# A change to a kernel

A Trainium2 kernel in raw Bass. Each change is traced through the code before it is run; then its result is given, and at the end why.

## The inputs

From the reference program:

~~~python
kernel_name = 'mk_adj_preln_d1_adj_512_c4a3c4'
_drawn_inputs = setup_inputs
def setup_inputs(seed: int = 0):
    np.random.seed(seed)
    _w = jnp.asarray
    def _rec_inputs():
        import jax
        import jax.numpy as jnp
        _gk = jax.random.key(seed)
        x = -0.0005963 + 1.001 * jax.random.normal(jax.random.fold_in(_gk, 1), (6144, 512), jnp.float32)
        _a = jax.random.bernoulli(jax.random.fold_in(_gk, 2), 0.00520833, (6144, 6144))
        _a = jnp.logical_or(_a, jnp.swapaxes(_a, -1, -2))
        _a = jnp.logical_or(_a, jnp.eye(6144, dtype=bool))
        adj = _a.astype(jnp.int32)
        return x, adj
    x, adj = _rec_inputs()
    def _L0_gnn_setup():
        import jax, jax.numpy as jnp
        import numpy as np
        N = 6144
        IN_FEATS = 512
        OUT_FEATS = 64
        NHEADS = 8
        ALPHA = 0.2
        NEG_BIG = -9000000000000000.0
        key = jax.random.key(seed)
        k_x, k_adj, k_w, k_a1, k_a2 = jax.random.split(key, 5)
        x = jax.random.normal(k_x, (N, IN_FEATS), dtype=jnp.float32)
        adj = jax.random.randint(k_adj, (N, N), 0, 2, dtype=jnp.int32)
        gain = 1.414
        bw = gain * np.sqrt(6.0 / (IN_FEATS + OUT_FEATS))
        W = jax.random.uniform(k_w, (NHEADS, IN_FEATS, OUT_FEATS), jnp.float32, -bw, bw)
        ba = gain * np.sqrt(6.0 / (OUT_FEATS + 1))
        a1 = jax.random.uniform(k_a1, (NHEADS, OUT_FEATS), jnp.float32, -ba, ba)
        a2 = jax.random.uniform(k_a2, (NHEADS, OUT_FEATS), jnp.float32, -ba, ba)
        return {'x': x, 'adj': adj, 'W': W, 'a1': a1, 'a2': a2}
    _L0_gnn_all = _L0_gnn_setup()
    _L0_gnn_in = {k: v for k, v in _L0_gnn_all.items() if k in ('W', 'a1', 'a2', )}
    del _L0_gnn_all
    return {
        "x": x,
        "adj": adj,
        "L0_gnn_W": _L0_gnn_in["W"],
        "L0_gnn_a1": _L0_gnn_in["a1"],
        "L0_gnn_a2": _L0_gnn_in["a2"],
    }
def setup_inputs(seed=0):
    import zlib
    import numpy as np
    out = dict(_drawn_inputs(seed))
    spreads = {}
    factors = {}
    for name, (base, spread) in spreads.items():
        noise = np.random.default_rng([zlib.crc32(name.encode()), seed]).standard_normal(out[name].shape)
        drawn = base * np.exp(spread * noise) if base else spread * noise
        out[name] = jnp.asarray(drawn.astype(out[name].dtype))
    for name, factor in factors.items():
        out[name] = (out[name] * factor).astype(out[name].dtype)
    return out
~~~

## The kernel

This version passes the check below. Parts that the changes do not touch are left out, as marked.

~~~python
import concourse.bass as bass
from concourse import mybir
from contextlib import ExitStack
def gat_kernel(nc, x, adj, w, a1, a2, out):
    dt = mybir.dt
    f32, f16, bf16, f8, i32, i16, u8, i8 = (dt.float32, dt.float16, dt.bfloat16, dt.float8e5, dt.int32,
                                           dt.int16, dt.uint8, dt.int8)
    ALU = mybir.AluOpType
    ACT = mybir.ActivationFunctionType
    AX = mybir.AxisListType
    N, D = x.shape
    H, _, F = w.shape
    P = 128
    KC = D // P
    HF = H * F
    FE = F + 1
    NU = N // (2 * P)
    NT = 2 * NU
    BT = 8
    NB = NT // BT
    BN = BT * P
    NS = NB * H
    UG = 8
    G = NU // UG
    RING = 4
    PART = 2 * 2 * 2 * FE
    CH = 4
    AC = CH * 2 * P
    NAC = N // AC
# ... lines 30 to 36 stand in the diff
    x_tiles = x.rearrange("(u j e) d -> u j e d", j=P, e=2)
    adj_tiles = adj.rearrange("(u j e) m -> u e j m", j=P, e=2)
    xb_tiles = x.rearrange("(b u j e) d -> b j u e d", u=BT // 2, j=P, e=2)
    out_tiles = out.rearrange("(b u j e) d -> b j u e d", u=BT // 2, j=P, e=2)
    with ExitStack() as ctx:
        def sb(name, shape, dtype):
            return ctx.enter_context(nc.sbuf_tensor(name, shape, dtype))
        def sem(name):
            return ctx.enter_context(nc.semaphore(name))
        def carve(region, at, shape, dtype, size):
            n = size
            for s in shape:
                n *= s
            piece = region[:, at:at + n].bitcast(dtype)
            if len(shape) > 1:
                names = "abcdef"[:len(shape)]
                piece = piece.rearrange(f"p ({' '.join(names)}) -> p {' '.join(names)}",
                                        **dict(zip(names, shape)))
            return piece, at + n
        AT_BYTES = 2 * NU * BN * 2
        arena = sb("arena", [P, AT_BYTES // 2 + NT * H * FE * 4], u8)
        adj_t, ring_at = carve(arena, 0, (2 * NU, BN), i16, 2)
        adj_t32, _ = carve(arena, 0, (2 * NU, BN // 2), i32, 4)
        hx, _ = carve(arena, AT_BYTES // 2, (NT, H, FE), f32, 4)
        parts, ring_at = carve(arena, ring_at, (2, CH, 2, 2, 2 * FE), f16, 2)
        s1b, ring_at = carve(arena, ring_at, (2, BN), f32, 4)
        cmp8, _ = carve(arena, ring_at, (RING, BN, 2), u8, 1)
        cmps, _ = carve(arena, ring_at, (RING, BN, 2), i8, 1)
        cmp32, ring_at = carve(arena, ring_at, (RING, BN // 2), i32, 4)
        b8, _ = carve(arena, ring_at, (RING, BN, 2), f8, 1)
        b32, ring_at = carve(arena, ring_at, (RING, BN // 2), i32, 4)
        c8, _ = carve(arena, ring_at, (RING, BN, 2), f8, 1)
        c32, ring_at = carve(arena, ring_at, (RING, BN // 2), i32, 4)
        sums, ring_at = carve(arena, ring_at, (BT, 2, FE), f32, 4)
        assert ring_at <= AT_BYTES // 2 + NT * H * FE * 4
        adj_in = sb("adj_in", [P, 2, AC], i32)
        mask = sb("mask", [P, N], u8)
        mask_units = mask[:, :].bitcast(bf16)
        neg_s2 = sb("neg_s2", [P, NT, H], f32)
        pattern = sb("pattern", [P, NU * H * 4], u8)
        pattern8 = pattern[:, :].bitcast(f8).rearrange("p (u h r e) -> p r e u h", h=H, r=2, e=2)
        pattern32 = pattern[:, :].bitcast(i32)
        coef = sb("coef", [P, H, NT, 2], f32)
        h_sum = sb("h_sum", [P, H, FE], f32)
        em = sb("em", [P, NT, H], f32)
        fm = sb("fm", [P, NT, H], f32)
        zero_col = sb("zero_col", [P, 1], f32)
        scratch = sb("scratch", [P, SCRATCH], u8)
        at = 0
        s_all, at = carve(scratch, at, (NT, 2 * H), f32, 4)
        h_colsum, at = carve(scratch, at, (HF,), f32, 4)
        keep = at
        xin, at = carve(scratch, at, (2, 2, D), f32, 4)
        w_sq, _ = carve(scratch, at, (KC, HF), f32, 4)
        hn_t, at = carve(scratch, at, (2, KC, 2, P), f32, 4)
        w_sb, at = carve(scratch, at, (KC, HF), f32, 4)
        v_sb, at = carve(scratch, at, (KC, 2 * H), f32, 4)
        assert at <= SCRATCH
        a_b, _ = carve(scratch, keep, (2, HF), f32, 4)
        wa, _ = carve(scratch, keep + 4096, (2, HF), f32, 4)
        at = keep
        temps = []
# ... lines 99 to 105 stand in the diff
        wsum, at4 = carve(scratch, at4, (BT, FE), f32, 4)
        fill, at4 = carve(scratch, at4, (BT, FE), f32, 4)
        att, at4 = carve(scratch, at4, (BT, F), f32, 4)
        attneg, at4 = carve(scratch, at4, (BT, F), f32, 4)
        attexp, at4 = carve(scratch, at4, (BT, F), f32, 4)
        empty, at4 = carve(scratch, at4, (BT,), f32, 4)
        inverse, at4 = carve(scratch, at4, (BT,), f32, 4)
        assert at4 <= SCRATCH
        ident = sb("ident", [P, P], f32)
        ones = ident
        small = sb("small", [P, 96], f32)
        stats = small[:, 0:12].rearrange("p (e s) -> p e s", e=2)
# ... lines 118 to 124 stand in the diff
        def own(engine, kind):
            engine.sem_inc(passed[kind], 1)
        def within(value, count):
            return nc.s_assert_within(value, 0, count - 1, skip_runtime_bounds_check_because=(
                "a shift of a loop's index, whose range is fixed, rounds down"))
        def halved(tile, count):
            return within(tile >> 1, count)
        def block_of(step):
            return within(step >> (H.bit_length() - 1), NB)
        def mask_chunk(slot, chunk):
            return nc.vector.tensor_scalar(mask[:, bass.ts(chunk, AC)], adj_in[:, slot, :], 0.0, float(TOP),
                                           ALU.is_gt, ALU.mult)
        def transpose_mask(sp, pairs, columns):
            return sp.dma_start_transpose(adj_t[:, pairs, columns].bitcast(bf16), mask_units)
        with ExitStack() as c1:
# ... lines 140 to 151 left out
            hnt_psum = sem1("hnt_psum")
            hnt_dve = sem1("hnt_dve")
            hnt_act = sem1("hnt_act")
            h_psum = sem1("h_psum")
            h_copied = sem1("h_copied")
            s_psum = sem1("s_psum")
            s_copied = sem1("s_copied")
            st_psum = sem1("st_psum")
            st_copied = sem1("st_copied")
            st_stored = [sem1(f"st_stored{k}") for k in range(2)]
            colsum_done = sem1("colsum_done")
            adj1_ready = [sem1(f"adj1_ready{k}") for k in range(2)]
# ... lines 164 to 169 stand in the diff
            def _(sp):
                for c in range(KC):
                    sp.dma_start(w_sb[:, c, :].rearrange("p (h f) -> p h f", f=F),
                                 w[:, c * P:(c + 1) * P, :].rearrange("h p f -> p h f")).then_inc(loaded, 16)
                sp.dma_start(a_b[:, 0, :], a1.rearrange("h f -> (h f)").partition_broadcast(P)).then_inc(loaded, 16)
                sp.dma_start(a_b[:, 1, :], a2.rearrange("h f -> (h f)").partition_broadcast(P)).then_inc(loaded, 16)
                sp.wait_ge(wa_summed, 2 * KC)
                with sp.Fori(0, NU // PI) as i:
# ... lines 178 to 183 stand in the diff
                            sp.wait_ge(mask1_ready, 2 + NAC * (2 * i + 1))
                            own(nc.sync, "sp")
                            transpose_mask(nc.sync, slice(0, NU), bass.ds(2 * i * P, P)).then_inc(tile1_moved, 16)
                        for _, c, q in unit_chunks(i, k):
                            sp.wait_ge(mask1_ready, q + 1)
                            sp.dma_start(adj_in[:, c % 2], adj_tiles[bass.ds(i, 1), k // 3, :, c * AC:(c + 1) * AC]
                                         .rearrange("u j m -> (u j) m")).then_inc(adj1_ready[c % 2], 16)
                    sp.wait_ge(mask1_ready, 2 + NAC * (2 * i + 2))
                    own(nc.sync, "sp")
                    transpose_mask(nc.sync, slice(0, NU), bass.ds((2 * i + 1) * P, P)).then_inc(tile1_moved, 16)
                for c in range(NAC):
                    sp.wait_ge(mask1_ready, NAC * BT + c + 1)
                    sp.dma_start(adj_in[:, c % 2], adj_tiles[BT // 2, BT % 2, :, c * AC:(c + 1) * AC]).then_inc(
                        adj1_ready[c % 2], 16)
            @block.gpsimd
            def _(pool):
                nc.gpsimd.memset(ident[:], 0.0).then_inc(setup, 1)
                pool.wait_ge(setup, 1)
                nc.gpsimd.affine_select(out=ident[:], in_=ident[:], compare_op=ALU.not_equal, fill=1.0, base=0,
                                        pattern=[[-1, P]], channel_multiplier=1).then_inc(consts, 1)
                nc.gpsimd.memset(hx[:, :, :, F:FE], 1.0).then_inc(consts, 1)
                nc.gpsimd.memset(h_colsum, 0.0).then_inc(colsum_done, 1)
                colsum = h_colsum.rearrange("p (h f) -> p h f", f=F)
                with pool.Fori(0, NU // PI) as i:
                    for k in range(PI):
                        n = PI * i + k
                        for e in range(2):
                            pool.wait_ge(h_copied, 2 + 2 * n + e + 1)
                            pool.wait_ge(colsum_done, 2 * n + e + 1)
                            nc.gpsimd.tensor_tensor(colsum, colsum, hx[:, bass.ds(2 * n + e, 1), :, 0:F].rearrange(
                                "p t h f -> p (t h) f"), ALU.add).then_inc(colsum_done, 1)
            @block.vector
            def _(dve):
                nc.vector.sem_inc(mask1_ready, 2)
                nc.vector.sem_inc(hnt_dve, 1)
                nc.vector.sem_inc(s_copied, 1)
                nc.vector.sem_inc(tile1_moved, 16)
                nc.vector.memset(zero_col[:], 0.0).then_inc(consts, 1)
                dve.wait_ge(loaded, 16 * (KC + 2))
                for c in range(KC):
                    for a in range(2):
# ... lines 225 to 227 left out
                        nc.vector.tensor_tensor(wa[:, a, :], w_sb[:, c, :], a_b[:, a, :], ALU.mult).then_inc(
                            wa_ready, 1)
                        dve.wait_ge(wa_ready, m + 1)
                        nc.vector.tensor_reduce(v_sb[:, c, a * H:(a + 1) * H], wa[:, a, :].rearrange(
                            "p (h f) -> p h f", f=F), AX.X, ALU.add).then_inc(wa_summed, 1)
                def statistics(i, k):
                    n = PI * i + k
                    dve.wait_ge(x_ready[k % 2], 16 * (PI // 2 * i + k // 2 + 1))
                    for e in range(2):
                        nc.vector.bn_stats(stats[:, e, :], xin[:, k % 2, e, :]).then_inc(stat_steps, 1)
                    for e in range(2):
                        dve.wait_ge(stat_steps, 5 * n + 1 + e)
                        own(nc.vector, "dve")
                        nc.vector.bn_aggr(mv[:, e, :], stats[:, e, :]).then_inc(stat_steps, 1)
                    dve.wait_ge(stat_steps, 5 * n + 4)
                    nc.vector.tensor_scalar(sd, mv[:, :, 1], EPS, None, ALU.add).then_inc(stat_steps, 1)
                    dve.wait_ge(sd_ready, n + 1)
                    nc.vector.reciprocal(rstd, sd).then_inc(norm_ready, 1)
# ... lines 246 to 268 stand in the diff
                    mask_chunk(c % 2, c).then_inc(mask1_ready, 1)
            @block.scalar
            def _(act):
                nc.scalar.sem_inc(hnt_act, 1)
                nc.scalar.sem_inc(h_copied, 2)
                nc.scalar.sem_inc(st_copied, 1)
                for k in range(2):
                    nc.scalar.sem_inc(st_stored[k], 16)
                act.wait_ge(consts, 3)
                def normalise(i, k):
                    n = PI * i + k
                    act.wait_ge(stat_steps, 5 * n + 5)
                    nc.scalar.activation(sd, sd, ACT.Sqrt, bias=zero_col[:, 0:1]).then_inc(sd_ready, 1)
                    act.wait_ge(norm_ready, 2 * n + 2)
# ... lines 283 to 315 stand in the diff
                    n = PI * i + k
                    for e in range(2):
                        pe.wait_ge(hn_ready, 2 * n + e + 1)
                        pe.wait_ge(hnt_act if e else hnt_dve, n + 1)
                        for c in range(KC):
# ... lines 321 to 353 stand in the diff
            partial = sem2("partial")
            reduced = sem2("reduced")
            shifted = sem2("shifted")
            exps = sem2("exps")
            lengths = sem2("lengths")
            bounded = sem2("bounded")
# ... lines 360 to 362 left out
            s1_all = s_all[:, :, 0:H]
            s2_all = s_all[:, :, H:2 * H]
            e_exp, f_exp, tgt, pow2, inv2 = temps
            def over_tiles(col):
                return col[:, None, :].broadcast_to([P, NT, H])
            @block.tensor
            def _(pe):
                pe.wait_ge(partial, 3)
                for c in range(KC):
                    last = nc.tensor.matmul(bank[1][:, :], ones[:, :], w_sq[:, c, :], start=(c == 0),
                                            stop=(c == KC - 1))
                last.then_inc(sums_psum, 1)
                nc.tensor.matmul(bank[0][:, :], ones[:, :], h_colsum, start=True, stop=True).then_inc(sums_psum, 1)
            @block.gpsimd
            def _(pool):
                pool.wait_ge(partial, 1)
                nc.gpsimd.partition_all_reduce(m2, m2p, P, bass.bass_isa.ReduceOp.max).then_inc(reduced, 1)
# ... lines 380 to 395 left out
            def _(dve):
# ... lines 397 to 403 left out
                nc.vector.tensor_tensor(w_sq, w_sb, w_sb, ALU.mult).then_inc(partial, 1)
                nc.vector.memset(ones[:, :], 1.0).then_inc(partial, 1)
                nc.vector.tensor_scalar(neg_s2[:, :, :], s2_all, -1.0, None, ALU.mult)
                dve.wait_ge(sums_psum, 1)
                nc.vector.tensor_reduce(h_bound, bank[1][:, :].rearrange("p (h f) -> p h f", f=F), AX.X,
                                        ALU.max).then_inc(lengths, 1)
                dve.wait_ge(reduced, 1)
                nc.vector.tensor_tensor(e_exp, s2_all, over_tiles(m2), ALU.subtract).then_inc(shifted, 1)
                step(nc.vector.tensor_tensor(tgt, s1_all, over_tiles(m2), ALU.add))
                nc.vector.tensor_scalar(pow2, tgt, 1.0 - SLOPE, 0.0, ALU.mult, ALU.min).then_inc(shifted, 1)
                nc.vector.tensor_scalar(inv2, tgt, SLOPE - 1.0, 0.0, ALU.mult, ALU.min).then_inc(shifted, 1)
# ... lines 415 to 417 left out
                step(nc.vector.tensor_scalar(cscale, cscale, 8192.0, None, ALU.mult))
                dve.wait_ge(exps, 4)
                nc.vector.tensor_tensor(fm[:, :, :], f_exp, over_tiles(cscale), ALU.mult)
                step(nc.vector.tensor_scalar(e_exp, e_exp, 32768.0, None, ALU.mult))
# ... lines 422 to 425 left out
                step(nc.vector.tensor_tensor(e_exp, e_exp, inv2, ALU.mult))
                nc.vector.tensor_tensor(em[:, :, :], e_exp, over_tiles(cscale), ALU.mult)
# ... lines 428 to 432 left out
                nc.vector.memset(h_sum[:, :, F:FE], float(N))
                nc.vector.tensor_copy(h_sum[:, :, 0:F], bank[0][:, :].rearrange("p (h f) -> p h f", f=F))
        with ExitStack() as c3:
            def sem3(name):
                return c3.enter_context(nc.semaphore(name))
            scaled_ready = [sem3("e_scaled"), sem3("f_scaled")]
            high_ready = [sem3("e_high"), sem3("f_high")]
            low_ready = [sem3("e_low"), sem3("f_low")]
            parts_stored = [sem3(f"parts_stored{k}") for k in range(2)]
            block = c3.enter_context(nc.Block())
            def factor(of, u):
                return of[:, bass.ds(2 * u, 2), :, None].broadcast_to([P, 2, H, FE])
            def part(slot, which, low):
# ... lines 446 to 470 stand in the diff
                    nc.scalar.sem_inc(parts_stored[k], 16)
                with act.Fori(0, NU // 2) as i:
# ... lines 473 to 488 stand in the diff
                    sp.wait_ge(parts_stored[k], 16 * (NU // 2 + 1))
        s1_ready = sem("s1_ready")
        parts_ready = [sem(f"parts_ready{j}") for j in range(2)]
        adj_ready = [sem(f"adj_ready{j}") for j in range(2)]
        mask_ready = sem("mask_ready")
        tile_moved = sem("tile_moved")
        cmp_act = sem("cmp_act")
        cmp_dve = sem("cmp_dve")
        b_ready = sem("b_ready")
        c_ready = sem("c_ready")
        pair_done = sem("pair_done")
        sums_ready = sem("sums_ready")
# ... lines 501 to 504 left out
        exp_ready = sem("exp_ready")
        pool_steps = sem("pool_steps")
        res_loaded = sem("res_loaded")
        res_stored = sem("res_stored")
        block = ctx.enter_context(nc.Block())
        PD0 = 2 * CH
# ... lines 511 to 516 stand in the diff
            return 2 * (k + 1) - sum(d <= k for d in DVE_CMP)
        def dve_count(k):
            return sum(d <= k for d in DVE_CMP)
        @block.sync
        def _(sp):
            sp.dma_start(s1b[:, 0, :], s1t_dram[0, 0:BN].partition_broadcast(P)).then_inc(s1_ready, 16)
            def step(s, with_adj, moves, with_s1):
                if with_s1:
                    sp.wait_ge(c_ready, RING + NU * s)
                    sp.wait_ge(s1_ready, 16 * (s + 1))
                    own(nc.sync, "sp")
                    nxt = s + 1
                    sp.dma_start(s1b[:, bass.ds(nxt & 1, 1), :].rearrange("p a n -> p (a n)"),
                                 s1t_dram[bass.ds(nxt & (H - 1), 1), bass.ds(block_of(nxt) * BN, BN)].rearrange(
                                     "a n -> (a n)").partition_broadcast(P)).then_inc(s1_ready, 16)
                def group(g):
                    for j in range(2):
                        sp.wait_ge(pair_done, UG * (G * s + g) + CH * j + CH)
                        own(nc.sync, "sp")
                        sp.dma_start(parts[:, j].rearrange("p u e x c -> p u (e x c)"),
                                     parts_dram[bass.ds(s & (H - 1), 1), bass.ds(UG * g + CH * j, CH)].rearrange(
                                         "h u p c -> p (h u) c")).then_inc(parts_ready[j], 16)
                        if with_adj:
                            sp.wait_ge(mask_ready, NAC + NAC * s + 2 * g + j - 1)
                            own(nc.sync, "sp")
                            tile = s + BT + 1
                            sp.dma_start(adj_in[:, j], adj_tiles[bass.ds(halved(tile, NT // 2), 1),
                                         bass.ds(tile & 1, 1), :, bass.ds((2 * g + j) * AC, AC)].rearrange(
                                             "u e j m -> (u e j) m")).then_inc(adj_ready[j], 16)
                group(0)
                if moves:
                    sp.wait_ge(mask_ready, NAC * (s + 1))
                    sp.wait_ge(c_ready, RING + NU * s)
                    own(nc.sync, "sp")
                    half = (block_of(s) + 1) & 1
                    transpose_mask(nc.sync, bass.ds(half * NU, NU), bass.ds((s & (BT - 1)) * P, P)).then_inc(
                        tile_moved, 16)
                with sp.Fori(1, G) as g:
                    group(g)
            with sp.Fori(0, MASKED) as s:
                step(s, True, True, True)
            step(MASKED, False, True, True)
            with sp.Fori(MOVED, NS - 1) as s:
# ... lines 560 to 562 left out
        def _(act):
            def compare(s, g, k):
                act.wait_ge(c_ready, NU * s + UG * g + k + 1)
                for e in range(2):
                    if e == 0 or k not in DVE_CMP:
                        nc.scalar.activation(
                            cmps[:, k % RING, :, e], s1b[:, bass.ds(s & 1, 1), :].rearrange("p a n -> p (a n)"),
                            ACT.Sign, bias=neg_s2[:, bass.ds((UG * g + k) * 2 + e, 1), bass.ds(s & (H - 1), 1)]
                            .rearrange("p a b -> p (a b)"), scale=-1.0).then_inc(cmp_act, 1)
# ... lines 572 to 574 left out
            def step(s):
                act.wait_ge(s1_ready, 16 * (s + 1))
                with act.Fori(0, G) as g:
                    for k in range(UG):
                        compare(s, g, k)
            step(0)
            with act.Fori(1, NS) as s:
                step(s)
                exponent(s)
            exponent(NS)
        @block.vector
        def _(dve):
            nc.vector.sem_inc(c_ready, RING)
# ... lines 588 to 601 stand in the diff
                half = block_of(s) & 1
                adjacency = adj_t32[:, bass.ds(half * NU + UG * g + k, 1), :].rearrange("p a n -> p (a n)")
                nc.vector.scalar_tensor_tensor(
# ... lines 605 to 610 stand in the diff
            def take_sums(s):
                dve.wait_ge(pair_done, PD0 + NU * s)
                dve.wait_ge(sums_taken, s)
                for t in range(BT):
                    nc.vector.tensor_reduce(sums[:, t], bank[t][:, 0:2 * HALF].rearrange(
                        "p (x l f) -> p x f l", x=2, l=2), AX.X, ALU.add).then_inc(sums_ready, 1)
            def invert(n):
                dve.wait_ge(wsum_ready, n)
                nc.vector.reciprocal(inverse, wsum[:, :, F]).then_inc(inverse_ready, 1)
            def next_mask(s, g, j):
                dve.wait_ge(adj_ready[j], 16 * (G * s + g + 1))
                dve.wait_ge(tile_moved, 16 * (s + 2))
                mask_chunk(j, 2 * g + j).then_inc(mask_ready, 1)
            def step(s, masks, moved, before):
                dve.wait_ge(s1_ready, 16 * (s + 1))
                dve.wait_ge(tile_moved, 16 * (moved + 1))
                for k in range(UG):
                    pair(s, 0, k)
                    if k == 2 and before:
# ... lines 630 to 632 left out
                if before:
                    invert(s)
                with dve.Fori(1, G) as g:
                    for k in range(UG):
# ... lines 637 to 640 left out
            with dve.Fori(1, MASKED) as s:
                step(s, True, s, True)
            step(MASKED, False, MASKED, True)
            with dve.Fori(MOVED, NS) as s:
                step(s, False, MOVED, True)
            take_sums(NS)
            invert(NS)
        @block.tensor
# ... lines 649 to 678 stand in the diff
        def _(pool):
            nc.gpsimd.sem_inc(sums_taken, 1)
            STEPS = 7
            sums_flat = sums.rearrange("p t x f -> p (t x) f")
            with pool.Fori(0, NB) as b:
                pool.dma_start(res.rearrange("p (u e) d -> p u (e d)", e=2),
                               xb_tiles[bass.ds(b, 1)].rearrange("b j u e d -> (b j) u (e d)")).then_inc(
                                   res_loaded, 16)
                with pool.Fori(0, H) as h:
                    s = H * b + h
# ... lines 689 to 691 left out
                    pool.wait_ge(sums_ready, 8 + 8 * (s + 1))
                    nc.gpsimd.tensor_tensor(sums_flat, sums_flat, coef[:, bass.ds(h, 1), bass.ds(BT * b, BT), :]
                                            .rearrange("p a t x -> p (a t x)")[:, :, None].broadcast_to(
                                                [P, 2 * BT, FE]), ALU.mult).then_inc(pool_steps, 1)
# ... lines 696 to 699 left out
                    own(nc.gpsimd, "pool")
                    nc.gpsimd.tensor_scalar(empty, wsum[:, :, F], 0.0, None, ALU.is_equal).then_inc(sums_taken, 1)
                    pool.wait_ge(sums_taken, s + 2)
                    nc.gpsimd.tensor_tensor(fill, h_sum[:, bass.ds(h, 1), :].broadcast_to([P, BT, FE]),
                                            empty[:, :, None].broadcast_to([P, BT, FE]), ALU.mult).then_inc(
# ... lines 705 to 708 left out
                    nc.gpsimd.tensor_tensor(att, wsum[:, :, 0:F], inverse[:, :, None].broadcast_to([P, BT, F]),
                                            ALU.mult).then_inc(pool_steps, 1)
                    after(4)
                    own(nc.gpsimd, "pool")
# ... lines 713 to 719 left out
                    cols = res[:, :, bass.ds(h * F, F)]
                    nc.gpsimd.tensor_tensor(cols, cols, att, ALU.add).then_inc(pool_steps, 1)
                    after(7)
                pool.dma_start(out_tiles[bass.ds(b, 1)].rearrange("b j u e d -> (b j) u (e d)"),
# ... lines 724 to 742 left out
~~~

## The check

Each version is built for the chip and then run in the instruction-level simulator with its race detector on. The run must end, and the outputs must be finite and agree with the reference within bounds. A version can fail by a data race, a semaphore race, a deadlock, NaN or inf, wrong values, a read of memory that it has not written, or a refusal by the build. The simulator fills memory that was never written with NaN and refuses most reads of bytes that still belong to an earlier tile.

## Change 1, to the kernel above

~~~diff
--- before.py
+++ after.py
@@ -30,7 +30,7 @@
     TOP = 0x78
     SLOPE = 0.2
     EPS = 1e-5
-    SCRATCH = 32 * 1024
+    SCRATCH = 33 * 1024 + 512
     PI = 6
     s1t_dram = nc.dram_tensor("s1t_dram", (H, N), f32).ap()
     parts_dram = nc.dram_tensor("parts_dram", (H, NU, P, PART), f16).ap()
@@ -99,7 +99,7 @@
         for _ in range(5):
             tmp, at = carve(scratch, at, (NT, H), f32, 4)
             temps.append(tmp)
-        scaled, at3 = carve(scratch, 0, (2, 2, H, FE), f32, 4)
+        scaled, at3 = carve(scratch, 0, (2, 2, 2, H, FE), f32, 4)
         staged, at3 = carve(scratch, at3, (2, H, 2, 2, 2 * FE), f16, 2)
         assert at3 <= SCRATCH
         res, at4 = carve(scratch, 0, (BT, D), f32, 4)
@@ -118,7 +118,7 @@
         mv = small[:, 12:16].rearrange("p (e s) -> p e s", e=2)
         sd, rstd, nmr = small[:, 16:18], small[:, 18:20], small[:, 20:22]
         m2p, m2, h_bound, cscale = (small[:, 24 + 8 * i:32 + 8 * i] for i in range(4))
-        s1t_sb = sb("s1t_sb", [H, 2, 2 * P], f32)
+        st_sb = sb("st_sb", [2 * H, 2, 2 * P], f32)
         bank = [ctx.enter_context(nc.psum_tensor(f"bank{i}", [P, 512], f32)) for i in range(8)]
         HALF = 2 * FE
         passed = {kind: sem(f"passed_{kind}") for kind in ("sp", "act", "pe", "dve", "pool")}
@@ -164,6 +164,8 @@
             mask1_ready = sem1("mask1_ready")
             tile1_moved = sem1("tile1_moved")
             block = c1.enter_context(nc.Block())
+            def following(i, k):
+                return (i, k + 1) if k + 1 < PI else (i + 1, 0)
             def unit_chunks(i, k):
                 return [(2 * i + k // 3, c, NAC * (2 * i + k // 3) + c) for c in (2 * (k % 3), 2 * (k % 3) + 1)]
             @block.sync
@@ -178,6 +180,7 @@
                     for k in range(PI):
                         n = PI * i + k
                         sp.wait_ge(hnt_psum, 2 * n + 2)
+                        own(nc.sync, "sp")
                         sp.dma_start(xin[:, k % 2], x_tiles[bass.ds(n, 1)].rearrange("u j e d -> (u j) e d")).then_inc(
                             x_ready[k % 2], 16)
                         if k == 3:
@@ -246,23 +249,31 @@
                     dve.wait_ge(norm_ready, 2 * n + 1)
                     nc.vector.scalar_tensor_tensor(out=nmr, in0=mv[:, :, 0], scalar=-1.0, in1=rstd,
                                                    op0=ALU.mult, op1=ALU.mult).then_inc(norm_ready, 1)
-                with dve.Fori(0, NU // PI) as i:
-                    statistics(i, 0)
+                def copy_hnt(i, k):
+                    n = PI * i + k
+                    dve.wait_ge(hnt_psum, 4 + 2 * n + 1)
+                    dve.wait_ge(h_psum, 2 * n + 2)
+                    nc.vector.tensor_copy(hn_t[:, k % 2, :, 0, :], bank[0][:, :].rearrange(
+                        "p (c j) -> p c j", c=KC)).then_inc(hnt_dve, 1)
+                def pairs(i, final):
                     for k in range(PI):
                         n = PI * i + k
-                        dve.wait_ge(hnt_psum, 4 + 2 * n + 1)
-                        dve.wait_ge(st_psum, n + 1)
-                        nc.vector.tensor_copy(hn_t[:, k % 2, :, 0, :], bank[0][:, :].rearrange(
-                            "p (c j) -> p c j", c=KC)).then_inc(hnt_dve, 1)
-                        if k + 1 < PI:
-                            statistics(i, k + 1)
                         for tile, c, q in unit_chunks(i, k):
                             dve.wait_ge(adj1_ready[c % 2], 16 * (NAC // 2 * tile + c // 2 + 1))
                             dve.wait_ge(tile1_moved, 16 * (tile + 1))
                             mask_chunk(c % 2, c).then_inc(mask1_ready, 1)
+                        if not (final and k == PI - 1):
+                            statistics(*following(i, k))
+                        if not (final and k == PI - 1):
+                            copy_hnt(*following(i, k))
                         dve.wait_ge(s_psum, n + 1)
                         nc.vector.tensor_copy(s_all[:, bass.ds(2 * n, 2), :], bank[4][:, 0:4 * H].rearrange(
                             "p (e a) -> p e a", e=2)).then_inc(s_copied, 1)
+                statistics(0, 0)
+                copy_hnt(0, 0)
+                with dve.Fori(0, NU // PI - 1) as i:
+                    pairs(i, False)
+                pairs(NU // PI - 1, True)
                 for c in range(NAC):
                     dve.wait_ge(adj1_ready[c % 2], 16 * (NAC // 2 * BT + c // 2 + 1))
                     dve.wait_ge(tile1_moved, 16 * (BT + 1))
@@ -283,33 +294,43 @@
                     for e in range(2):
                         nc.scalar.activation(xin[:, k % 2, e, :], xin[:, k % 2, e, :], ACT.Relu,
                                              bias=nmr[:, e:e + 1], scale=rstd[:, e:e + 1]).then_inc(hn_ready, 1)
-                with act.Fori(0, NU // PI) as i:
-                    normalise(i, 0)
+                def copy_hnt(i, k):
+                    n = PI * i + k
+                    act.wait_ge(hnt_psum, 4 + 2 * n + 2)
+                    act.wait_ge(h_psum, 2 * n + 2)
+                    nc.scalar.copy(hn_t[:, k % 2, :, 1, :], bank[1][:, :].rearrange(
+                        "p (c j) -> p c j", c=KC)).then_inc(hnt_act, 1)
+                def copy_h(n, e):
+                    act.wait_ge(h_psum, 4 + 2 * n + e + 1)
+                    nc.scalar.copy(hx[:, bass.ds(2 * n + e, 1), :, 0:F].rearrange("p t h f -> p (t h) f"),
+                                   bank[2 + e][:, :].rearrange("p (h f) -> p h f", f=F)).then_inc(h_copied, 1)
+                def pairs(i, final):
                     for k in range(PI):
                         n = PI * i + k
-                        act.wait_ge(hnt_psum, 4 + 2 * n + 2)
+                        if not (final and k == PI - 1):
+                            normalise(*following(i, k))
                         act.wait_ge(st_psum, n + 1)
-                        nc.scalar.copy(hn_t[:, k % 2, :, 1, :], bank[1][:, :].rearrange(
-                            "p (c j) -> p c j", c=KC)).then_inc(hnt_act, 1)
-                        if k + 1 < PI:
-                            normalise(i, k + 1)
-                        for e in range(2):
-                            act.wait_ge(h_psum, 2 * n + e + 1)
-                            nc.scalar.copy(hx[:, bass.ds(2 * n + e, 1), :, 0:F].rearrange("p t h f -> p (t h) f"),
-                                           bank[2 + e][:, :].rearrange("p (h f) -> p h f", f=F)).then_inc(h_copied, 1)
-                        act.wait_ge(st_psum, 2 + n + 1)
                         act.wait_ge(st_stored[k % 2], 16 * (PI // 2 * i + k // 2 + 1))
-                        nc.scalar.copy(s1t_sb[:, k % 2, :], bank[5][0:H, 0:2 * P]).then_inc(st_copied, 1)
+                        nc.scalar.copy(st_sb[:, k % 2, :], bank[5][0:2 * H, 0:2 * P]).then_inc(st_copied, 1)
                         act.wait_ge(st_copied, n + 2)
                         own(nc.scalar, "act")
-                        act.dma_start(s1t_dram[:, bass.ds(n * (2 * P), 2 * P)], s1t_sb[:, k % 2, :]).then_inc(
+                        act.dma_start(s1t_dram[:, bass.ds(n * (2 * P), 2 * P)], st_sb[0:H, k % 2, :]).then_inc(
                             st_stored[k % 2], 16)
+                        copy_h(n, 0)
+                        if not (final and k == PI - 1):
+                            copy_hnt(*following(i, k))
+                        copy_h(n, 1)
+                normalise(0, 0)
+                copy_hnt(0, 0)
+                with act.Fori(0, NU // PI - 1) as i:
+                    pairs(i, False)
+                pairs(NU // PI - 1, True)
                 for k in range(2):
                     act.wait_ge(st_stored[k], 16 * (NU // 2 + 1))
             @block.tensor
             def _(pe):
                 nc.tensor.sem_inc(hnt_psum, 4)
-                nc.tensor.sem_inc(st_psum, 2)
+                nc.tensor.sem_inc(h_psum, 4)
                 pe.wait_ge(consts, 3)
                 pe.wait_ge(wa_summed, 2 * KC)
                 def transposes(i, k):
@@ -321,33 +342,35 @@
                             last = nc.tensor.transpose(bank[e][:, c * P:(c + 1) * P],
                                                        xin[:, k % 2, e, c * P:(c + 1) * P], ident[:])
                         last.then_inc(hnt_psum, 1)
-                def products(i, k):
-                    n = PI * i + k
-                    pe.wait_ge(hnt_dve, n + 2)
-                    pe.wait_ge(hnt_act, n + 2)
-                    pe.wait_ge(s_copied, n + 1)
-                    for e in range(2):
+                def pairs(i, final):
+                    for k in range(PI):
+                        n = PI * i + k
+                        pe.wait_ge(hnt_dve, n + 2)
+                        pe.wait_ge(hnt_act, n + 2)
+                        pe.wait_ge(st_copied, n + 1)
                         for c in range(KC):
-                            last = nc.tensor.matmul(bank[4][:, e * 2 * H:(e + 1) * 2 * H], hn_t[:, k % 2, c, e, :],
-                                                    v_sb[:, c, :], start=(c == 0), stop=(c == KC - 1))
-                    last.then_inc(s_psum, 1)
-                    for e in range(2):
-                        pe.wait_ge(h_copied, 2 * n + e + 1)
-                        for c in range(KC):
-                            last = nc.tensor.matmul(bank[2 + e][:, :], hn_t[:, k % 2, c, e, :], w_sb[:, c, :],
+                            last = nc.tensor.matmul(bank[5][0:2 * H, 0:2 * P], v_sb[:, c, :], hn_t[:, k % 2, c, :, :],
                                                     start=(c == 0), stop=(c == KC - 1))
-                        last.then_inc(h_psum, 1)
-                    pe.wait_ge(st_copied, n + 1)
-                    for c in range(KC):
-                        last = nc.tensor.matmul(bank[5][0:H, 0:2 * P], v_sb[:, c, 0:H], hn_t[:, k % 2, c, :, :],
-                                                start=(c == 0), stop=(c == KC - 1))
-                    last.then_inc(st_psum, 1)
-                with pe.Fori(0, NU // PI) as i:
-                    transposes(i, 0)
-                    for k in range(PI):
-                        if k + 1 < PI:
-                            transposes(i, k + 1)
-                        products(i, k)
+                        last.then_inc(st_psum, 1)
+                        for e in range(2):
+                            pe.wait_ge(h_copied, 2 * n + e + 1)
+                            for c in range(KC):
+                                last = nc.tensor.matmul(bank[2 + e][:, :], hn_t[:, k % 2, c, e, :], w_sb[:, c, :],
+                                                        start=(c == 0), stop=(c == KC - 1))
+                            last.then_inc(h_psum, 1)
+                            if e == 0 and not (final and k == PI - 1):
+                                transposes(*following(i, k))
+                        pe.wait_ge(st_copied, n + 2)
+                        pe.wait_ge(s_copied, n + 1)
+                        own(nc.tensor, "pe")
+                        for e in range(2):
+                            last = nc.tensor.transpose(bank[4][:, e * 2 * H:(e + 1) * 2 * H],
+                                                       st_sb[:, k % 2, e * P:(e + 1) * P], ident[0:2 * H, 0:2 * H])
+                        last.then_inc(s_psum, 1)
+                transposes(0, 0)
+                with pe.Fori(0, NU // PI - 1) as i:
+                    pairs(i, False)
+                pairs(NU // PI - 1, True)
         with ExitStack() as c2:
             def sem2(name):
                 return c2.enter_context(nc.semaphore(name))
@@ -446,25 +469,35 @@
                 return staged[:, slot, :, :, which, low * FE:(low + 1) * FE].rearrange("p h e f -> p e h f")
             @block.gpsimd
             def _(pool):
-                nc.gpsimd.sem_inc(scaled_ready[1], 1)
-                with pool.Fori(0, NU) as u:
-                    pool.wait_ge(low_ready[1], u + 1)
-                    nc.gpsimd.tensor_tensor(scaled[:, 1], hx[:, bass.ds(2 * u, 2)], factor(fm, u), ALU.mult).then_inc(
-                        scaled_ready[1], 1)
+                nc.gpsimd.sem_inc(low_ready[1], 2)
+                with pool.Fori(0, NU // 2) as i:
+                    for k in range(2):
+                        u = 2 * i + k
+                        pool.wait_ge(low_ready[1], u + 1)
+                        nc.gpsimd.tensor_tensor(scaled[:, k, 1], hx[:, bass.ds(2 * u, 2)], factor(fm, u),
+                                                ALU.mult).then_inc(scaled_ready[1], 1)
+                    pool.wait_ge(high_ready[1], 2 * i + 2)
+                    pool.wait_ge(low_ready[1], 2 * i + 3)
+                    nc.gpsimd.tensor_tensor(part(1, 1, 1), scaled[:, 1, 1], part(1, 1, 0),
+                                            ALU.subtract).then_inc(low_ready[1], 1)
             @block.vector
             def _(dve):
-                for which in range(2):
-                    nc.vector.sem_inc(low_ready[which], 1)
+                nc.vector.sem_inc(low_ready[0], 2)
                 with dve.Fori(0, NU // 2) as i:
                     for k in range(2):
                         u = 2 * i + k
                         dve.wait_ge(low_ready[0], u + 1)
-                        nc.vector.tensor_tensor(scaled[:, 0], hx[:, bass.ds(2 * u, 2)], factor(em, u),
+                        nc.vector.tensor_tensor(scaled[:, k, 0], hx[:, bass.ds(2 * u, 2)], factor(em, u),
                                                 ALU.mult).then_inc(scaled_ready[0], 1)
-                        for which in (1, 0):
-                            dve.wait_ge(high_ready[which], u + 1)
-                            nc.vector.tensor_tensor(part(k, which, 1), scaled[:, which], part(k, which, 0),
-                                                    ALU.subtract).then_inc(low_ready[which], 1)
+                    for k in range(2):
+                        u = 2 * i + k
+                        if k == 0:
+                            dve.wait_ge(high_ready[1], u + 1)
+                            nc.vector.tensor_tensor(part(0, 1, 1), scaled[:, 0, 1], part(0, 1, 0),
+                                                    ALU.subtract).then_inc(low_ready[1], 1)
+                        dve.wait_ge(high_ready[0], u + 1)
+                        nc.vector.tensor_tensor(part(k, 0, 1), scaled[:, k, 0], part(k, 0, 0),
+                                                ALU.subtract).then_inc(low_ready[0], 1)
             @block.scalar
             def _(act):
                 for k in range(2):
@@ -473,16 +506,16 @@
                     for k in range(2):
                         u = 2 * i + k
                         act.wait_ge(parts_stored[k], 16 * (i + 1))
-                        for which, before in ((1, 1), (0, 0)):
-                            act.wait_ge(scaled_ready[which], u + 1 + before)
-                            nc.scalar.copy(part(k, which, 0), scaled[:, which]).then_inc(high_ready[which], 1)
+                        for which in (1, 0):
+                            act.wait_ge(scaled_ready[which], u + 1)
+                            nc.scalar.copy(part(k, which, 0), scaled[:, k, which]).then_inc(high_ready[which], 1)
             @block.sync
             def _(sp):
                 with sp.Fori(0, NU // 2) as i:
                     for k in range(2):
                         u = 2 * i + k
                         for which in range(2):
-                            sp.wait_ge(low_ready[which], u + 2)
+                            sp.wait_ge(low_ready[which], u + 3)
                         sp.dma_start(parts_dram[:, bass.ds(u, 1)].rearrange("h u p c -> p (h u) c"),
                                      staged[:, k].rearrange("p h e x c -> p h (e x c)")).then_inc(parts_stored[k], 16)
                 for k in range(2):
@@ -511,6 +544,7 @@
         MASKED = NS - BT - 1
         MOVED = NS - BT
         DVE_CMP = (1, 4, 7)
+        FIRST = 2
         MASK_AT = (5, 7)
         ACT_N = 2 * UG - len(DVE_CMP)
         def act_count(k):
@@ -588,14 +622,16 @@
             nc.vector.sem_inc(mask_ready, NAC)
             nc.vector.sem_inc(sums_ready, 8)
             nc.vector.sem_inc(tile_moved, 16)
+            def compare(s, g, k):
+                dve.wait_ge(c_ready, UG * (G * s + g) + k + 1)
+                nc.vector.tensor_scalar(
+                    cmp8[:, k % RING, :, 1], s1b[:, bass.ds(s & 1, 1), :].rearrange("p a n -> p (a n)"),
+                    neg_s2[:, bass.ds((UG * g + k) * 2 + 1, 1), bass.ds(s & (H - 1), 1)].rearrange("p a b -> p (a b)"),
+                    255.0, ALU.is_gt, ALU.mult).then_inc(cmp_dve, 1)
             def pair(s, g, k):
                 now = UG * (G * s + g) + k
                 slot = k % RING
                 if k in DVE_CMP:
-                    nc.vector.tensor_scalar(cmp8[:, slot, :, 1], s1b[:, bass.ds(s & 1, 1), :].rearrange(
-                        "p a n -> p (a n)"), neg_s2[:, bass.ds((UG * g + k) * 2 + 1, 1),
-                                                    bass.ds(s & (H - 1), 1)].rearrange("p a b -> p (a b)"), 255.0,
-                        ALU.is_gt, ALU.mult).then_inc(cmp_dve, 1)
                     dve.wait_ge(cmp_dve, len(DVE_CMP) * (G * s + g) + dve_count(k))
                 dve.wait_ge(cmp_act, ACT_N * (G * s + g) + act_count(k))
                 dve.wait_ge(pair_done, PD0 - RING + now + 1)
@@ -605,6 +641,8 @@
                     out=b32[:, slot, :], in0=cmp32[:, slot, :],
                     scalar=pattern32[:, bass.ds((UG * g + k) * H + (s & (H - 1)), 1)], in1=adjacency,
                     op0=ALU.bitwise_and, op1=ALU.bitwise_and).then_inc(b_ready, 1)
+                if k + 1 in DVE_CMP:
+                    compare(s, g, k + 1)
                 nc.vector.scalar_tensor_tensor(
                     out=c32[:, slot, :], in0=cmp32[:, slot, :], scalar=-1, in1=adjacency,
                     op0=ALU.bitwise_xor, op1=ALU.bitwise_and).then_inc(c_ready, 1)
@@ -649,30 +687,39 @@
         def _(pe):
             nc.tensor.sem_inc(pair_done, PD0)
             def step(s):
-                def group(g, first, final):
-                    for k in range(UG):
-                        now = UG * (G * s + g) + k
-                        if k % CH == 0:
-                            pe.wait_ge(parts_ready[k // CH], 16 * (G * s + g + 1))
-                        pe.wait_ge(b_ready, now + 1)
-                        pe.wait_ge(c_ready, RING + now + 1)
-                        own(nc.tensor, "pe")
+                def wait_for(g, k):
+                    now = UG * (G * s + g) + k
+                    if k % CH == 0:
+                        pe.wait_ge(parts_ready[k // CH], 16 * (G * s + g + 1))
+                    pe.wait_ge(b_ready, now + 1)
+                    pe.wait_ge(c_ready, RING + now + 1)
+                    own(nc.tensor, "pe")
+                def products(k, e, t, start, stop):
+                    for which, of in enumerate((b8, c8)):
+                        last = nc.tensor.matmul(
+                            bank[t][:, which * HALF:(which + 1) * HALF], of[:, k % RING, t * P:(t + 1) * P, e],
+                            parts[:, k // CH, k % CH, e, which, :], start=start and which == 0,
+                            stop=stop and which == 1, skip_group_check=True)
+                    return last
+                def pairs(g, ks, final=False):
+                    for k in ks:
+                        wait_for(g, k)
                         for e in range(2):
                             for t in range(BT):
-                                if first and k == 0 and e == 0:
-                                    pe.wait_ge(sums_ready, 8 * s + t + 1)
-                                    own(nc.tensor, "pe")
-                                for which, of in enumerate((b8, c8)):
-                                    last = nc.tensor.matmul(
-                                        bank[t][:, which * HALF:(which + 1) * HALF],
-                                        of[:, k % RING, t * P:(t + 1) * P, e], parts[:, k // CH, k % CH, e, which, :],
-                                        start=(first and k == 0 and e == 0 and which == 0),
-                                        stop=(final and k == UG - 1 and e == 1 and which == 1),
-                                        skip_group_check=True)
+                                last = products(k, e, t, False, final and k == UG - 1 and e == 1)
                         last.then_inc(pair_done, 1)
-                group(0, True, False)
+                for k in range(FIRST):
+                    wait_for(0, k)
+                for t in range(BT):
+                    pe.wait_ge(sums_ready, 8 * s + t + 1)
+                    own(nc.tensor, "pe")
+                    for k in range(FIRST):
+                        for e in range(2):
+                            last = products(k, e, t, k == 0 and e == 0, False)
+                last.then_inc(pair_done, FIRST)
+                pairs(0, range(FIRST, UG))
                 with pe.Fori(1, G) as g:
-                    group(g, False, False)
+                    pairs(g, range(UG))
             with pe.Fori(0, NS) as s:
                 step(s)
         @block.gpsimd
~~~

### Trace

1. Constants: NU=24, NT=48, H=8, FE=65, PI=6, NAC=6, G=3, UG=8, RING=4, PD0=8. Hunks in order:
- `SCRATCH` grows to 34304 bytes.
- `scaled` gains a slot axis.
- `st_sb` [16,2,256] replaces `s1t_sb`.
- Helper `following`; one `own` on SP.
- Phase 1 DVE, ACT and PE reordered; `h_psum` starts at 4, `st_psum` at 0; bank 4 is filled by transposes of `st_sb`.
- Phase 3: `scaled[:, k, which]`, `low_ready` start 2, Pool takes the odd-u subtract.
- Phase 4: `compare` moves between the b and c ops; PE's first two pairs go tile-major with `then_inc(pair_done, FIRST)`.

2. Space. `scaled` 2·2·2·8·65·4 = 16640 and `staged` 16640 give 33280 ≤ 34304, so the assert holds. SBUF bytes per partition: arena 49152+99840 = 148992, adj_in 8192, mask 6144, neg_s2 1536, pattern 768, coef 3072, h_sum 2080, em+fm 3072, zero_col 4, scratch 34304, ident 512, small 384, st_sb 2048. The total is 211108. The Trainium skill, "SBUF — State Buffer", gives about 208 KiB usable, leaving about 1,700 bytes before padding.

3. `hn_t` slot n%2. Can `copy_hnt(n)` overwrite it while pair n−2 reads it? The readers are the bank 5 matmuls and the bank 2/3 matmuls. The wait `h_psum, 2 * n + 2`, with start 4, needs 2n−2 real increments, so both e of pair n−2. n=0 needs 2, n=1 needs 4, n=2 needs 6, n=23 needs 48 of a final 52. The Trainium skill, "TensorE: Matmul & The Clock Gate", states that matmuls end in program order, so the earlier bank 5 matmuls of pair n−2 are covered too.

4. Banks 0 and 1. `transposes(n)` waits `hnt_*` ≥ n+1 (start 1), that is copy n−1 done. The copies wait `hnt_psum` at 4+2n+1 and 4+2n+2. DVE reads only bank 0 and ACT only bank 1.

5. Bank 5 and `st_sb`. PE waits `st_copied, n + 1` (start 1, copy n−1 done), writes [16,256] and increments `st_psum` to n+1, the value ACT waits for now that the start of 2 is gone. The copy into slot n%2 must follow two readers from pair n−2. The DMA is held off by `st_stored`. The PE transposes precede the matmul behind `st_psum` n+1. The first reads of `st_sb`, by DMA and PE, both wait `st_copied, n + 2`.

6. Banks 2, 3, 4. `h_copied, 2 * n + e + 1` (start 2) means copy 2n+e−2 is done. `copy_h` waits 4+2n+e+1: 5 for the first and 52 for the last, matching 4+48. Each transpose takes an SBUF [16,128] input with a 16×16 identity and writes [128,16] fp32 at columns 16e. Column e·128+j of `st_sb` is node (e,j), which matches `s_all[:, 2n+e]` with s1 in rows 0–7 and s2 in rows 8–15. `s_copied, n + 1` guards against DVE's read of pair n−1.

7. Is there a cycle in phase 1? ACT's `normalise(n+1)` needs DVE's `statistics(n+1)`, which follows the masks of unit n and needs x load n+1. SP issues that load after the adj loads of unit n, which need only the masks of n−1, and after `hnt_psum` 2n+4 (transposes n−1). At n=5, SP waits `mask1_ready` 14 before load 6, and DVE reaches 14 before `statistics(1,0)`. PE's `transposes(n+1)` needs `hn_ready`, which ACT gives at the top of its trip. ACT's `copy_hnt(n+1)` needs those transposes, which PE issues before h(n,1). `x_ready` for (1,0) is 16·4, the fourth load of slot 0. Every wait points backwards.

8. `rstd` and `nmr` of n+1 are written after `sd_ready` n+2. That Sqrt follows both Relus of n on ACT's FIFO queue. `sd` of n+1 follows DVE's wait on `norm_ready` 2n+1, so the reciprocal has read it.

9. Phase 3, `low_ready[1]` now has two incrementers. Can a wait be met by the wrong one?
- Pool's start of 2 is the only thing that can meet its own wait for 1, and everything else descends from it.
- DVE's u=0 subtract brings it to 3.
- Pool's u=1 subtract waits `low_ready[1], 2 * i + 3` = 3 and brings it to 4.
- DVE's u=2 subtract waits `high_ready[1]` 3, which descends from Pool's u=2 multiply, queued behind the u=1 subtract.
The Trainium skill, "GPSIMD Engine Reference", has each core finish its share of one instruction before starting the next, with completion when all eight are done, so the subtract completes first. Its warning concerns cross-core partitions, and these ops are elementwise. The value is therefore 3+u after unit u: SP's `u + 3`, 26 at u=23.

10. Slots of `scaled`. Both multiplies wait u+1 against start 2, that is subtract u−2 done, the last reader of slot k; that subtract had waited on ACT's copy. ACT waits `scaled_ready` u+1 with no start left. Low halves of `staged` are written after `high_ready`, so after ACT's `parts_stored` wait. Pool's new operands are all SBUF; on a float16 output there the Trainium skill does not say, so this stays a build risk.

11. `compare(s,g,k+1)` fires at k=0, 3, 6, giving three `cmp_dve` increments per group as before. With now'=now+1 it waits `c_ready` now'+1 (start 4), so c of now'−4, the last reader of that slot, is done. At now'=4 the wait is for 5, met by c of pair 0, already issued. The c op after it reads slot k, a different slot. `pair` still waits `cmp_dve` before the b op.

12. PE's first two pairs. PE waits b and c of k=0 and 1, then `sums_ready` 8s+t+1. DVE's pairs 0–2 need `pair_done` at most 24s+7, below the 24s+8 left by step s−1. The body under `k == 2 and before` is left out; `take_sums(s)` as printed needs only 24s+8. `pair_done` then jumps from 24s+8 to 24s+10. DVE's pair 4 waits 24s+9 and one increment alone meets it; SP's thresholds are multiples of 4. The sum per step is 2+6+16 = 24. `start` is set once per bank, on k=0, e=0, which=0; which=1 uses other columns and finds its bits clear, and the order of additions per bank is unchanged. An increment of 2 on a matmul is new to this kernel and is a second build risk.

13. Weighing. No unordered access, cycle or count mismatch was found. The riskiest new access is the shared `low_ready[1]`, closed by `pool.wait_ge(low_ready[1], 2 * i + 3)` on one side and Pool's completion order on the other. Left over are the margin of about 1,700 bytes, the increment of 2 and Pool's mixed-dtype subtract. The forecast is a pass.

Verdict before the run: it passes the check (chance of passing: 76 in 100).

### Result

The version passed the check.

## Why change 1 passed

A near version failed with a data race:

~~~text
RaceCondition: Single-core race (core 0)
WRITE(arena) without proper synchronization with prior op READ(arena) which is DVE instruction #375, but this WRITE is only synchronized with DVE instructions through #374.
Prior Instruction I-3108 : DVE TensorScalarPtr out=[dt.int32@arena_set+32800:[[37248, 128], [1, 512]]] in=[dt.int32@arena_set+28704:[[37248, 128], [1, 512]], -1, dt.int32@arena_set:[[37248, 128], [1, 512]]] op0=AluOpType.bitwise_xor reverse0=False op1=AluOpType.bitwise_and reverse1=False apply_transpose=False is_tensor_scalar_addr=False is_scalar_tensor_tensor=True is_tensor_tensor_scan=False negate_second_output=False  update:S[c_ready]++1
[cut]
~~~

From that version to this one:

~~~diff
--- before.py
+++ after.py
@@ -624,4 +624,5 @@
             nc.vector.sem_inc(tile_moved, 16)
             def compare(s, g, k):
+                dve.wait_ge(c_ready, UG * (G * s + g) + k + 1)
                 nc.vector.tensor_scalar(
                     cmp8[:, k % RING, :, 1], s1b[:, bass.ds(s & 1, 1), :].rearrange("p a n -> p (a n)"),
~~~

The ring `cmp8` is the weak place. `compare(s, g, k + 1)` now issues between the b op and the c op of pair k and overwrites slot (k+1) % RING, last read by the c op of pair k − 3. `dve.wait_ge(c_ready, UG * (G * s + g) + k + 1)` orders them: `c_ready` starts at 4, so compare 4 needs 5, the c op of pair 0.

The near version lacks that wait. I-3108 is the `bitwise_xor` op reading int32 offset 28704, byte 114816 = 98304+8320+8192, slot 0 of `cmp32`. The writer is cut from the message, but the code leaves one candidate: ACT's writes into slot 0 wait on `c_ready` themselves, and compare 4 is the only DVE write into that slot. The rule for this pair comes from the message: this write must be synchronized with the prior read, and here the sync covers #374, not the read #375. Likely #374 is compare 1, waited on through `cmp_dve` but now issued just before c of pair 0; pair 3's wait for `pair_done` 8 is met by the start value. Before the change, compare 1 followed c of pair 0, so the `cmp_dve` wait covered that read.

The Trainium skill, "VectorE: DVE Perf Modes", measures same-engine read-after-write going stale. A chip was not run.

The trace in hindsight. Step 11 decided it: "At now'=4 the wait is for 5, met by c of pair 0" is likely the pair in the near version's message. Step 13 named `low_ready[1]` as riskiest, while the near run points to the `c_ready` wait in `compare`; the trace did not note that the move lost the cover of the `cmp_dve` wait. Step 12 rested on the left-out body under `k == 2 and before`; step 8 rested on ACT queue order. The result settles, for build and simulator only, the margin of about 1,700 bytes, `then_inc(pair_done, FIRST)` on a matmul and Pool's float16 subtract output.

To carry over. When a write into a ring slot is moved earlier on its engine's queue, find the slot's last reader and check that an explicit wait still covers it. A wait on a neighbouring instruction of that engine stops covering the reader once that instruction moves ahead of it.
